# Graph layer summing ReLU edge messages per node, with residual output projection

A Trainium2 kernel in raw Bass, and a series of changes to it. Each change is traced through the code, then its result is given.

The kernel normalises node rows, multiplies them by split high and low weights, and stores K and Q rows in `k_table` and `q_table`. It then walks 208 groups of 512 edges, four to a body: each group loads its edges, a 48-row Q window and, but for group 0, gathered K rows, forms ReLU messages in `m_hi` and `m_lo`, and adds their sums per node into `ft`. Later bodies multiply finished blocks of `ft` by the output weights, add the output bias and the input rows, and store the result. The tensor, vector, scalar, GPSIMD and sync queues run concurrently and are ordered by explicit semaphores. Several buffers are reused: `q_parts` lies in `m_hi`, and `br_raw`, `out_x` and `result` lie in `pre`.

## The inputs

The reference program's inputs, by name, type and shape:

~~~text
x: float32 [6250, 256]
src: int32 [106250]
dst: int32 [106250]
edge_attr_256: float32 [106250, 256]
L0_gnn_Wq: float32 [256, 256]
L0_gnn_bq: float32 [256]
L0_gnn_Wk: float32 [256, 256]
L0_gnn_bk: float32 [256]
L0_gnn_We: float32 [256, 256]
L0_gnn_be: float32 [256]
L0_gnn_Wr: float32 [256, 256]
L0_gnn_br: float32 [256]
~~~

## The kernel

This version passes the check below. Parts that the changes do not touch are left out, as marked.

~~~python
import numpy as np
import concourse.bass as bass
from concourse import mybir
from contextlib import ExitStack
LANES = 128
NODES = 6250
EDGES = 106250
D = 256
HALVES = D // LANES
BLOCKS = 52
ROWS = BLOCKS * LANES
TILES = 4
GROUP = TILES * LANES
GROUPS = -(-EDGES // GROUP)
UNROLL = 4
BODIES = GROUPS // UNROLL
CHUNKS = 2
GPART = GROUPS // CHUNKS
WIN = 48
PASSES = -(-NODES // WIN)
NO_NODE = -1
EPS = 1e-5
NODE_BLOCKS = 50
NODE_PAIRS = NODE_BLOCKS // 2
FIRST_PAIRS = 2
PAIR_ORDER = tuple(range(FIRST_PAIRS, NODE_PAIRS)) + tuple(range(FIRST_PAIRS))
BLOCK_ORDER = tuple(2 * v + i for v in PAIR_ORDER for i in range(2))
EDGE_PAIRS = TILES // 2
ALL_PAIRS = NODE_PAIRS + EDGE_PAIRS
ALL_BLOCKS = 2 * ALL_PAIRS
NORM_PARTS = ((0, 4), (4, 8), (8, 16), (16, 28), (28, 40), (40, NODE_BLOCKS), (NODE_BLOCKS, ALL_BLOCKS))
NODE_PARTS = len(NORM_PARTS) - 1
FIRST_PAIR = tuple(a // 2 for a, _ in NORM_PARTS)
NRING = 4
FIRST_Q = NRING
Q_BODIES = NODE_BLOCKS - FIRST_Q
Q_SPAN = 2 * LANES - WIN
CLEAR_AHEAD = 2
CLEAR_BODIES = NODE_BLOCKS - CLEAR_AHEAD
BR_LO = 32
STATS_AHEAD = 8
STATS_OF_PAIR = (4, 4) + (3,) * 8 + (4, 3, 3)
POOL_FROM = 5
VECTOR_PAIRS = range(14, 20)
ROOT_STEPS = (None, 1, 3, 7, 13, 16, None)
INVERSE_STEPS = (None, 1, 4, 8, 14, 17, None)
LEAD = 2
WARM_TURNS = 40
WARM_BETWEEN = 8
WARM_LAST = 20
EMPTY_BLOCK = -(-NODES // LANES)
EMPTY_STEP = PAIR_ORDER.index(EMPTY_BLOCK // 2)
STATIC_BODIES = BODIES - 2
FIRST_IDX = STATIC_BODIES * UNROLL
OUT_LAG = 6
OUT_BODIES = BODIES - OUT_LAG
TAIL = tuple(range(OUT_BODIES, -(-NODES // LANES)))
OUT_SPAN = (OUT_LAG - 2) * LANES
LAST_TILES = -(-EDGES // LANES) - (GROUPS - 1) * TILES
# ... lines 60 to 63 left out
assert STATS_AHEAD + sum(STATS_OF_PAIR) == NODE_BLOCKS
assert EMPTY_BLOCK == NODE_BLOCKS - 1 and EMPTY_BLOCK % 2 == 1 and EMPTY_STEP < NODE_PAIRS - 1
assert GROUPS % UNROLL == 0 and GROUPS % CHUNKS == 0 and PASSES * WIN <= ROWS
def gnn_program(nc, x, dst_groups, dst_lanes, src_lanes, edges, Wq, bq, Wk, bk, We, be, Wr, br, out):
    F32, F32R = mybir.dt.float32, mybir.dt.float32r
    I32, I16, U32 = mybir.dt.int32, mybir.dt.int16, mybir.dt.uint32
    ALU, ACT, AX = mybir.AluOpType, mybir.ActivationFunctionType, mybir.AxisListType
    k_table = nc.dram_tensor("k_table", (EMPTY_BLOCK * LANES, D), F32, kind="Internal").ap()
    q_table = nc.dram_tensor("q_table", (2, NODE_BLOCKS * LANES, D), F32R, kind="Internal").ap()
    rel_table = nc.dram_tensor("rel_table", (GROUPS, GROUP), I16, kind="Internal").ap()
    range_table = nc.dram_tensor("range_table", (2, GROUPS), F32, kind="Internal").ap()
    x_blocks = x.rearrange("(b p) d -> b p d", p=LANES)
    out_blocks = out.rearrange("(b p) d -> b p d", p=LANES)
    k_blocks = k_table.rearrange("(b p) d -> b p d", p=LANES)
    q_blocks = q_table.rearrange("s (b p) d -> s b p d", p=LANES)
    ctx = ExitStack()
    with ctx:
        def sb(name, shape, dt):
            return ctx.enter_context(nc.sbuf_tensor(name, shape, dt))
        def pb(name, shape):
            return ctx.enter_context(nc.psum_tensor(name, shape, F32))
        def sem(name):
            return ctx.enter_context(nc.semaphore(name))
        ident = sb("ident", [LANES, LANES], F32)
        window_cols = sb("window_cols", [LANES, PASSES * WIN], I16)
        lane_wrap = sb("lane_wrap", [2 * WIN, 1], F32)
        nought = sb("nought", [LANES, 1], F32)
        lane_node = sb("lane_node", [2 * WIN, PASSES], F32)
        lane_raw = lane_node
        lane_id = sb("lane_id", [2 * WIN, 1], F32)
        src_idx = sb("src_idx", [LANES, GROUPS, TILES], I32)
        dst_idx = sb("dst_idx", [LANES, GROUPS, TILES], I32)
        rel_idx = sb("rel_idx", [LANES, GROUPS, TILES], F32)
        rel_g = sb("rel_g", [GPART, CHUNKS, GROUP], I16)
        top_g = sb("top_g", [GPART, CHUNKS], F32)
        low_g = sb("low_g", [GPART, CHUNKS], F32)
        win_g = sb("win_g", [GPART, CHUNKS], F32)
        ranges = sb("ranges", [LANES, 2, GROUPS], F32)
        spans = sb("spans", [LANES, GROUPS], F32)
        span = sb("span", [LANES, 1], F32)
        behind = sb("behind", [LANES, 1], F32)
        before = sb("before", [LANES, 1], F32)
        table_of = sb("table_of", [LANES, 1], F32)
        in_order = sb("in_order", [LANES, 1], F32)
        narrow = sb("narrow", [LANES, 1], F32)
        win_f = sb("win_f", [LANES, GROUPS], F32)
        win_tab = sb("win_tab", [LANES, GROUPS], I32)
        more_passes = sb("more_passes", [LANES, 1], I32)
        w_hi = sb("w_hi", [LANES, HALVES, 2 * D], F32R)
        w_lo = sb("w_lo", [LANES, HALVES, 2 * D], F32R)
        we_hi = sb("we_hi", [LANES, HALVES, D], F32R)
        we_lo = sb("we_lo", [LANES, HALVES, D], F32R)
        wr_hi = sb("wr_hi", [LANES, HALVES, D], F32R)
        wr_lo = sb("wr_lo", [LANES, HALVES, D], F32R)
        bq_hi = sb("bq_hi", [1, D], F32R)
        bq_lo = sb("bq_lo", [1, D], F32R)
        br_rows = sb("br_rows", [LANES, D], F32R)
        br_high = sb("br_high", [BR_LO + 1, D], F32R)
        bias_lanes = sb("bias_lanes", [LANES, LANES], F32R)
        stats = sb("stats", [LANES, ALL_BLOCKS, 6], F32)
        norm = sb("norm", [LANES, 6, ALL_BLOCKS], F32)
        minus_mean, diff, var, root, rstd, shift = (norm[:, i, :] for i in range(6))
        def norm_of(a, part):
            return a[:, NORM_PARTS[part][0]:NORM_PARTS[part][1]]
        def at(a, k):
            return a[:, k:k + 1]
        hn = sb("hn", [LANES, NRING, D], F32)
        hT_hi = sb("hT_hi", [LANES, NRING, D], F32R)
        hT_lo = sb("hT_lo", [LANES, NRING, D], F32R)
        ft = sb("ft", [LANES, HALVES, ROWS], F32)
        edge = sb("edge", [LANES, 4, HALVES, GROUP], F32)
        edge_hi = sb("edge_hi", [LANES, 2, HALVES, GROUP], F32R)
        edge_lo = sb("edge_lo", [LANES, 2, HALVES, GROUP], F32R)
        k_rows = sb("k_rows", [LANES, 4, TILES, D], F32)
        idx = sb("idx", [LANES, 4, TILES], I32)
        q_win = sb("q_win", [2 * WIN + 2, 4, D], F32R)
        rel_row = sb("rel_row", [2 * WIN, 4, GROUP], I16)
        pick = sb("pick", [2 * WIN + 2, 2, GROUP], F32R)
        send = sb("send", [LANES, 2, TILES, WIN], F32R)
        pre = sb("pre", [LANES, 2, TILES * D], F32)
        m_hi = sb("m_hi", [LANES, 2, TILES * D], F32R)
        m_lo = sb("m_lo", [LANES, 2, TILES * D], F32R)
        x_edge = edge[:, UNROLL - 1].rearrange("p h e -> p (h e)").rearrange("p (t d) -> p t d", d=D)
        x_all = ft[:].rearrange("p h r -> p (h r)").rearrange("p (b d) -> p b d", d=D)
        out_x = pre[:, 0].rearrange("p (s d) -> p s d", d=D)
        result = pre[:, 1].rearrange("p (s d) -> p s d", d=D)
        k_out = k_rows[:, 0:2].rearrange("p s t d -> p (s t d)").rearrange("p (v n) -> p v n", n=2 * D)
        q_parts = m_hi[:].rearrange("p s (b d) -> p b s d", d=D)
        dst_g = pre[0:GPART, 0, :].bitcast(I32).rearrange("p (c e) -> p c e", c=CHUNKS)
        w_raw = k_rows[:, 2].rearrange("p t d -> p (t d)").rearrange("p (h n) -> p h n", h=HALVES)
        we_raw = k_rows[:, 3, 0:HALVES]
        wr_raw = k_rows[:, 3, HALVES:2 * HALVES]
        sum_rows = sb("sum_rows", [LANES, 2, D], F32)
        bias_raw = sb("bias_raw", [1, 3, D], F32)
        br_raw = pre[:, 1, 0:D]
        xq, hq = hn[:, 0, :], hn[:, 1, :]
        q_next = hn[:, 2:4, :].bitcast(F32R)
        def pair_ring(own, more):
            own = own[:].rearrange("p (a b) d -> p a (b d)", a=2)
            more = more.rearrange("p (a n) -> p a n", a=2)
            return (own[:, 0], own[:, 1], more[:, 0], more[:, 1])
        pair_hi, pair_lo = pair_ring(hT_hi, m_lo[:, 0]), pair_ring(hT_lo, m_lo[:, 1])
        body_base, ahead = win_f, spans
        gap = rel_g[0:2 * WIN, 0, :]
        p_edge = pb("p_edge", [LANES, 2, TILES * D])
        p_tail = p_edge[:].rearrange("p s (v n) -> p (s v) n", v=2)
        p_sum = pb("p_sum", [LANES, 2, 512])
        p_turn = pb("p_turn", [LANES, 2, 512])
        p_res = p_turn[:, 1, 0:D]
        p_next = p_sum[:, 1, 0:D]
        p_first = p_edge[:].rearrange("p s (v n) -> p s v n", v=2)[:, :, :, 0:D]
        s_dst = sem("dst_loaded")
        s_lanes = sem("lanes_loaded")
        s_src = sem("source_numbers_loaded")
        s_wk = sem("k_weights_loaded")
        s_wload = sem("q_weights_and_biases_loaded")
        s_brload = sem("output_bias_loaded")
        s_eload = sem("edge_weights_loaded")
        s_range = sem("range_stored")
        s_ranges = sem("ranges_loaded")
        s_rel = sem("rel_stored")
        s_prep = sem("prep_step")
        s_tab = sem("window_table_ready")
        s_table = sem("function_table_loaded")
        s_klow = sem("k_weights_low_ready")
        s_wsplit = sem("node_weights_split")
        s_esplit = sem("edge_weights_split")
        s_zero = sem("zeroed")
        s_const = sem("constants_ready")
        s_later = sem("later_constants_ready")
        s_rsplit = sem("output_weights_split")
        s_blank = sem("bias_operands_blank")
        s_x = [sem(f"x_loaded_{c}") for c in range(NODE_PARTS)]
        s_xedge = sem("x_rows_of_first_edges_gathered")
        s_bias = sem("bias_rows_added")
        s_bhi = sem("bias_hi_ready")
        s_blo = sem("bias_lo_ready")
        s_bqrow = sem("bias_rows_in_q_windows")
        s_norm = sem("layernorm_step")
        s_var = sem("variance_ready")
        s_root = sem("deviation_ready")
        s_inv = sem("reciprocal_ready")
        s_mean = sem("means_ready")
        s_rstd = sem("rstd_ready")
        s_shift = sem("shift_ready")
        s_stats = sem("row_statistics_ready")
        s_cleared = sem("ft_blocks_cleared")
        s_unused = sem("unused_columns_cleared")
        s_hn0 = sem("hn_of_first_blocks_ready")
        s_hn1 = sem("hn_of_second_blocks_ready")
        s_hT = sem("h_transposed")
        s_hhi = sem("hT_hi_ready")
        s_hlo = sem("hT_lo_ready")
        s_kp = sem("k_product_done")
        s_qp = sem("q_product_done")
        s_kcopy = sem("k_copied")
        s_qhi = sem("q_hi_ready")
        s_qlo = sem("q_lo_ready")
        s_kstore = [sem(f"k_table_stored_{v}") for v in range(NRING)]
        s_qfirst = [sem(f"first_q_stored_{v}") for v in range(FIRST_PAIRS)]
        s_xq = sem("q_x_loaded")
        s_hq = sem("q_h_ready")
        s_hqT = sem("q_h_transposed")
        s_hqhi = sem("q_hT_hi_ready")
        s_hqlo = sem("q_hT_lo_ready")
        s_qnp = sem("next_q_product_done")
        s_qnhi = sem("next_q_hi_ready")
        s_qnlo = sem("next_q_lo_ready")
        s_qnext = sem("next_q_stored")
        s_edge = [sem(f"edge_loaded_{u}") for u in range(UNROLL)]
        s_row = [sem(f"rel_row_loaded_{u}") for u in range(UNROLL)]
        s_win = [sem(f"q_window_loaded_{u}") for u in range(UNROLL)]
        s_rows = [sem(f"k_rows_gathered_{u}") for u in range(UNROLL)]
        s_go = sem("gathers_may_start")
        s_wrote = sem("gather_descriptors_written")
        s_go_act = sem("scalar_may_go_on")
        s_idx = sem("idx_ready")
        s_ehi = sem("edge_hi_ready")
        s_elo = sem("edge_lo_ready")
        s_gap = sem("gap_ready")
        s_pick1 = sem("pick_rows_of_bias_set")
        s_pick = sem("pick_ready")
        s_send = sem("send_ready")
        s_prod = sem("edge_product_done")
        s_pre = sem("pre_ready")
        s_mhi = sem("m_hi_ready")
        s_mlo = sem("m_lo_ready")
        s_sum = sem("sum_done")
        s_part = sem("part_ready")
        s_turn = sem("part_transposed")
        s_ft = sem("ft_added")
        s_xo = sem("out_x_loaded")
        s_xtail = sem("tail_x_loaded")
        s_fhi = sem("ft_hi_ready")
        s_flo = sem("ft_lo_ready")
        s_outp = sem("out_product_done")
        s_fin = sem("out_ready")
        s_out = sem("out_stored")
        s_tail = sem("tail_stored")
        s_blank_sums = sem("sum_rows_blank")
        s_nought = sem("nought_ready")
        s_go_sp = sem("sync_may_go_on")
        def after(eng, semaphore, n):
            if isinstance(n, int) and n < 0:
                return
            eng.wait_ge(semaphore, n + 1)
        def k_stored(eng, i):
            if i < 0:
                return
            eng.wait_ge(s_kstore[i % NRING], 16 * (i // NRING + 1 + (1 if i == NODE_PAIRS - 1 else 0)))
        def one_block(blocks, b):
            if isinstance(b, int):
                return blocks[b]
            return blocks[bass.ds(b, 1)].rearrange("a p d -> (a p) d")
        def one(t, b):
            return t[:, bass.ds(b, 1), :].rearrange("p b d -> p (b d)")
        def visit(it, u):
            body, slot = it + u // UNROLL, u % UNROLL
            return body, slot, body * UNROLL + slot, body // BODIES, body % BODIES
        def window_start(eng, w, ps):
            if isinstance(ps, int) and ps == 0:
                return w
            return nc.s_assert_within(eng.snap(w + ps * WIN), 0, NODE_BLOCKS * LANES - WIN, skip_runtime_bounds_check_because=(
                "either there is one pass, or the window table is all zeros"))
        def passes_of(eng):
            eng.wait_ge(s_tab, 1)
            return eng.value_load(more_passes[0:1, 0:1], min_val=0, max_val=PASSES - 1) * BODIES + BODIES
        def pairs_of_passes(eng):
            eng.wait_ge(s_tab, 1)
            return eng.value_load(more_passes[0:1, 0:1], min_val=0, max_val=PASSES - 1) * (BODIES // 2) + BODIES // 2
        SPAN_STEPS = 2 * CHUNKS + 10
        REL_STEPS = SPAN_STEPS + 1 + CHUNKS
        PREP_STEPS = SPAN_STEPS + 4 + CHUNKS + 2
        def out_block(it):
            return (it + OUT_BODIES) % BODIES
        def k_place(i, j):
            if i == NODE_PAIRS - 1 and j == 1:
                return p_turn[:, 1, 0:D]
            return p_sum[:, i % 2, j * D:(j + 1) * D]
        def x_rows(k):
            return x_all[:, BLOCK_ORDER[k], :] if k < NODE_BLOCKS else x_edge[:, k - NODE_BLOCKS, :]
        block = ctx.enter_context(nc.Block())
        @block.sync
        def _(sp):
            def load_x(c):
                first, end = NORM_PARTS[c]
                for b0, b1 in ((first + FIRST_Q, min(end + FIRST_Q, NODE_BLOCKS)), (0, end - Q_BODIES)):
                    if b0 < b1:
                        sp.dma_start(x_all[:, b0:b1, :], x_blocks[b0:b1].rearrange("b p d -> p b d"))\
                            .then_inc(s_x[c], 16)
            def load_weight(w_ap, dst, loaded):
                sp.dma_start(dst, w_ap.rearrange("(h p) n -> p h n", p=LANES)).then_inc(loaded, 16)
            for c in range(5):
                load_x(c)
            for n, b_ap in enumerate((bq, bk, be)):
                sp.dma_start(bias_raw[:, n, :], b_ap.rearrange("(a n) -> a n", a=1)).then_inc(s_wload, 16)
            for row in (0, BR_LO):
                sp.dma_start(br_raw[row:row + 1, :], br.rearrange("(a n) -> a n", a=1)).then_inc(s_brload, 16)
            def store_k(i):
                v = PAIR_ORDER[i]
                if i == EMPTY_STEP:
                    after(sp, s_kcopy, 2 * i + 1)
                    sp.dma_start(k_blocks[2 * v], k_out[:, i % NRING, 0:D]).then_inc(s_kstore[i % NRING], 16)
                else:
                    after(sp, s_kcopy, 2 * i + 1)
                    sp.dma_start(k_blocks[2 * v:2 * v + 2].rearrange("b p d -> p b d"),
                                 k_out[:, i % NRING, :].rearrange("p (b d) -> p b d", d=D))\
                        .then_inc(s_kstore[i % NRING], 16)
            def store_first_q(v):
                after(sp, s_qhi, 2 * v + 1)
                after(sp, s_qlo, 2 * v + 1)
                for b in (2 * v, 2 * v + 1):
                    sp.dma_start(q_blocks[:, b].rearrange("s p d -> p s d").bitcast(F32),
                                 q_parts[:, b].bitcast(F32)).then_inc(s_qfirst[v], 16)
            def load_edge(it, u):
                body, slot, n, _, gb = visit(it, u)
                after(sp, s_elo, n - 4)
                g = gb * UNROLL + slot
                src = edges[g] if isinstance(g, int) else edges[bass.ds(g, 1)].rearrange("a p h e -> (a p) h e")
                sp.dma_start(edge[:, slot], src).then_inc(s_edge[slot], 16)
            for i in range(NODE_PAIRS):
                if i < NODE_PAIRS - 1:
                    store_k(i)
                if i == 2:
                    load_x(5)
                if i == 3:
                    load_weight(Wq, w_raw[:, :, D:2 * D], s_wload)
                if i == 4:
                    sp.dma_start(dst_g[:], dst_groups.rearrange("(p c) e -> p c e", c=CHUNKS)).then_inc(s_dst, 16)
                if i == 5:
                    load_weight(We, we_raw[:], s_eload)
                if i == 6:
                    load_weight(Wr, wr_raw[:], s_eload)
                if i == 8:
                    sp.dma_start(src_idx[:], src_lanes).then_inc(s_src, 16)
                if i == 10:
                    load_edge(0, 0)
                if i == 16:
                    sp.wait_ge(s_prep, 2 * CHUNKS)
                    sp.dma_start(range_table[0].rearrange("(p c) -> p c", c=CHUNKS), low_g[:]).then_inc(s_range, 16)
                    sp.dma_start(range_table[1].rearrange("(p c) -> p c", c=CHUNKS), top_g[:]).then_inc(s_range, 16)
                if i == 19:
                    sp.wait_ge(s_range, 32)
                    sp.dma_start(ranges[:], range_table.unsqueeze(0).to_broadcast([LANES, 2, GROUPS]))\
                        .then_inc(s_ranges, 16)
                if i == 14:
                    sp.dma_start(dst_idx[:], dst_lanes).then_inc(s_lanes, 16)
                if i == 18:
                    load_edge(0, 1)
                if i == 22:
                    load_edge(0, 2)
                if i == 21:
                    sp.wait_ge(s_blo, 2)
                    for n, part in enumerate((bq_hi, bq_lo)):
                        sp.dma_start(q_win[2 * WIN + n:2 * WIN + n + 1, :, :].bitcast(F32),
                                     part[:].bitcast(F32).unsqueeze(1).to_broadcast([1, UNROLL, D]))\
                            .then_inc(s_bqrow, 16)
            sp.wait_ge(s_prep, REL_STEPS)
            sp.dma_start(rel_table.rearrange("(p c) e -> p c e", c=CHUNKS), rel_g[:]).then_inc(s_rel, 16)
            def load_row(it, u):
                body, slot, n, _, gb = visit(it, u)
                after(sp, s_pick, n - 4)
                g = gb * UNROLL + slot
                sp.dma_start(rel_row[:, slot, :], rel_table[bass.ds(g, 1), :].to_broadcast([2 * WIN, GROUP]))\
                    .then_inc(s_row[slot], 16)
            def load_window(it, u):
                body, slot, n, ps, gb = visit(it, u)
                g = gb * UNROLL + slot
                w = sp.value_load(win_tab[0:1, bass.ds(g, 1)], min_val=0, max_val=NODES - WIN)
                w0 = window_start(sp, w, ps)
                after(sp, s_prod, n - 4)
                for s in range(2):
                    sp.dma_start(q_win[s * WIN:(s + 1) * WIN, slot, :].bitcast(F32),
                                 q_table[s, bass.ds(w0, WIN), :].bitcast(F32)).then_inc(s_win[slot], 16)
            def load_next_x(it):
                source = one_block(x_blocks, it + FIRST_Q)
                after(sp, s_hq, it - 1)
                sp.dma_start(xq, source).then_inc(s_xq, 16)
            def store_next_q(it):
                if isinstance(it, int):
                    target = q_blocks[:, it + FIRST_Q].rearrange("s p d -> p s d")
                else:
                    target = q_blocks[:, bass.ds(it + FIRST_Q, 1)].rearrange("s a p d -> (a p) s d")
                after(sp, s_qnhi, it)
                after(sp, s_qnlo, it)
                sp.dma_start(target.bitcast(F32), q_next.bitcast(F32)).then_inc(s_qnext, 16)
            bodies = passes_of(sp)
            store_first_q(0)
            sp.wait_ge(s_hT, ALL_PAIRS)
            load_next_x(0)
            sp.wait_ge(s_rel, 16)
            for u in range(2):
                load_row(0, u)
            store_first_q(1)
            sp.wait_ge(s_qfirst[0], 16 * 2)
            for u in range(2):
                load_window(0, u)
            load_row(0, 2)
            load_window(0, 2)
            load_edge(0, 3)
            load_row(0, 3)
            load_window(0, 3)
            def load_tail_x():
                for t, b in enumerate(TAIL):
                    sp.dma_start(out_x[:, 1 + t, :], x_blocks[b]).then_inc(s_xtail, 16)
            def load_out_x(it):
                source = one_block(x_blocks, out_block(it))
                after(sp, s_fin, it - 1)
                sp.dma_start(out_x[:, 0, :], source).then_inc(s_xo, 16)
            def store_out(it):
                target = one_block(out_blocks, out_block(it))
                after(sp, s_fin, it)
                sp.dma_start(target, result[:, 0, :]).then_inc(s_out, 16)
            def loads(it):
                if not isinstance(it, int):
                    sp.wait_ge(s_qnext, (it - 2) * 16)
                elif it > 2:
                    sp.wait_ge(s_qnext, (min(it, Q_BODIES + 2) - 2) * 16)
                for u in range(UNROLL):
                    if u == 1 and (not isinstance(it, int) or it > 1):
                        store_next_q(it - 2)
                    load_edge(it, u)
                    load_row(it, u)
                    load_window(it, u)
                    if u == 2 and (not isinstance(it, int) or it < Q_BODIES):
                        load_next_x(it)
                    if u == 3:
                        if not isinstance(it, int) or it > 1:
                            store_out(it - 2)
                        load_out_x(it - 1)
            def later_loads(it):
                for u in range(UNROLL):
                    load_edge(it, u)
                    load_row(it, u)
                    load_window(it, u)
                    if u == 3:
                        store_out(it - 2)
                        load_out_x(it - 1)
            sp.wait_ge(s_qfirst[1], 16 * 2)
            for it in range(1, Q_BODIES + 2):
                loads(it)
            load_tail_x()
            sp.wait_ge(s_qnext, Q_BODIES * 16)
            for it in range(Q_BODIES + 2, STATIC_BODIES):
                later_loads(it)
            with sp.Fori(STATIC_BODIES, bodies) as it:
                later_loads(it)
            store_out(bodies - 2)
            load_out_x(bodies - 1)
            store_out(bodies - 1)
            for t, b in enumerate(TAIL):
                sp.wait_ge(s_fin, bodies + t + 1)
                sp.dma_start(out_blocks[b], result[:, 1 + t, :]).then_inc(s_tail, 16)
            sp.wait_ge(s_out, bodies * 16)
            sp.sem_inc(s_go_sp, 1)
            sp.wait_ge(s_tail, 16 * len(TAIL))
        @block.gpsimd
        def _(pool):
            linked = [0]
            def link(ins):
                linked[0] += 1
                ins.then_inc(s_norm, 1)
                pool.wait_ge(s_norm, linked[0])
            nc.gpsimd.memset(ident[:], 0.0).then_inc(s_zero, 1)
            nc.gpsimd.iota(lane_raw[:], pattern=[[WIN, PASSES]], base=0, channel_multiplier=1,
                           allow_small_or_imprecise_dtypes=True).then_inc(s_const, 1)
            nc.gpsimd.iota(lane_id[:], pattern=[[0, 1]], base=0, channel_multiplier=1,
                           allow_small_or_imprecise_dtypes=True).then_inc(s_const, 1)
            pool.wait_ge(s_zero, 1)
            nc.gpsimd.affine_select(out=ident[:], in_=ident[:], compare_op=ALU.not_equal, fill=1.0, base=0,
                                    pattern=[[-1, LANES]], channel_multiplier=1).then_inc(s_const, 1)
            nc.gpsimd.memset(x_all[:, NODE_BLOCKS:BLOCKS, :], 0.0).then_inc(s_unused, 1)
            nc.gpsimd.iota(window_cols[:], pattern=[[1, PASSES * WIN]], base=0, channel_multiplier=0,
                           allow_small_or_imprecise_dtypes=True).then_inc(s_later, 1)
            def mean(part):
                blocks = slice(*NORM_PARTS[part])
                m = norm_of(minus_mean, part)
                pool.wait_ge(s_stats, NORM_PARTS[part][1])
                link(nc.gpsimd.tensor_tensor(m, stats[:, blocks, 1], stats[:, blocks, 4], ALU.add))
                nc.gpsimd.tensor_scalar(m, m, -0.5, None, ALU.mult).then_inc(s_mean, 1)
            def variance(part):
                blocks = slice(*NORM_PARTS[part])
                d, v = (norm_of(a, part) for a in (diff, var))
                link(nc.gpsimd.tensor_tensor(d, stats[:, blocks, 1], stats[:, blocks, 4], ALU.subtract))
                link(nc.gpsimd.tensor_tensor(d, d, d, ALU.mult))
                link(nc.gpsimd.tensor_scalar(d, d, D / 4.0, None, ALU.mult))
                link(nc.gpsimd.tensor_tensor(v, stats[:, blocks, 2], stats[:, blocks, 5], ALU.add))
                link(nc.gpsimd.tensor_tensor(v, d, v, ALU.add))
                nc.gpsimd.tensor_scalar(v, v, 1.0 / D, EPS, ALU.mult, ALU.add).then_inc(s_var, 1)
            def refine(part):
                d, v, r = (norm_of(a, part) for a in (diff, var, rstd))
                pool.wait_ge(s_var, part + 1)
                pool.wait_ge(s_inv, part + 1)
                link(nc.gpsimd.tensor_tensor(d, r, r, ALU.mult))
                link(nc.gpsimd.tensor_tensor(d, d, v, ALU.mult))
# ... lines 519 to 624 left out
        def _(act):
            def deviation(part):
                act.wait_ge(s_var, part + 1)
                nc.scalar.activation(norm_of(root, part), norm_of(var, part), ACT.Sqrt).then_inc(s_root, 1)
# ... lines 629 to 633 left out
            def centre(i, j):
                k = 2 * i + j
                act.wait_ge(s_mean, max(p for p, f in enumerate(FIRST_PAIR) if f <= i) + 1)
                after(act, s_hT, i - 2)
                nc.scalar.activation(hn[:, k % NRING, :], x_rows(k), ACT.Relu,
                                     bias=at(minus_mean, k)).then_inc((s_hn0, s_hn1)[j], 1)
            def h_hi(i):
                after(act, s_hT, i)
                after(act, s_kp, i - NRING)
                nc.scalar.activation(pair_hi[i % NRING], p_turn[:, i % 2, :], ACT.Copy).then_inc(s_hhi, 1)
# ... lines 644 to 666 left out
            def first_q_high(v):
                after(act, s_qp, v)
                for j in range(2):
                    nc.scalar.activation(q_parts[:, 2 * v + j, 0], p_first[:, v, j], ACT.Copy,
                                         scale=at(rstd, BLOCK_ORDER.index(2 * v + j))).then_inc(s_qhi, 1)
            def copy_idx(it, u):
                _, slot, n, _, gb = visit(it, u)
                nc.scalar.copy(idx[:, slot, :], src_idx[:, bass.ds(gb * UNROLL + slot, 1), :]
                               .rearrange("p a t -> p (a t)")).then_inc(s_idx, 1)
            def edge_high(it, u):
                body, slot, n, _, _ = visit(it, u)
                act.wait_ge(s_edge[slot], 16 * (body + 1))
                after(act, s_prod, n - 2)
                nc.scalar.activation(edge_hi[:, slot % 2], edge[:, slot], ACT.Copy).then_inc(s_ehi, 1)
# ... lines 681 to 726 left out
            def message_high(it, u, tiles=TILES):
                _, slot, n, _, _ = visit(it, u)
                cols = slice(0, tiles * D)
                after(act, s_pre, n)
                nc.scalar.activation(m_hi[:, slot % 2, cols], p_edge[:, slot % 2, cols], ACT.Relu).then_inc(s_mhi, 1)
            def take_sum(it, u):
                _, slot, n, _, _ = visit(it, u)
                after(act, s_sum, n)
                after(act, s_turn, n - 2)
                nc.scalar.activation(sum_rows[0:WIN, slot % 2, :], p_sum[0:WIN, 0, 0:D], ACT.Copy)\
                    .then_inc(s_part, 1)
            def ft_high(it):
# ... lines 739 to 745 left out
            def next_h(it):
                after(act, s_hqT, it - 1)
                act.wait_ge(s_xq, (it + 1) * 16)
                if not isinstance(it, int):
                    act.sem_inc(s_go_act, 1)
                nc.scalar.activation(hq, xq, ACT.Relu, bias=shift[:, bass.ds(it, 1)],
                                     scale=rstd[:, bass.ds(it, 1)]).then_inc(s_hq, 1)
            def next_h_high(it):
                after(act, s_hqT, it)
                after(act, s_qnp, it - 1)
                nc.scalar.activation(hT_hi[:, 1, :], p_next, ACT.Copy).then_inc(s_hqhi, 1)
            def next_q_high(it):
                after(act, s_qnp, it)
                if not (isinstance(it, int) and it == 0):
                    act.wait_ge(s_qnext, it * 16)
                nc.scalar.activation(q_next[:, 0, :], p_next, ACT.Copy).then_inc(s_qnhi, 1)
            def output_bias_high():
                act.wait_ge(s_brload, 16 * 2)
                act.wait_ge(s_blank, 4)
                nc.scalar.activation(br_rows[0:1, :], br_raw[0:1, :], ACT.Copy).then_inc(s_bhi, 1)
                nc.scalar.activation(br_high[BR_LO:BR_LO + 1, :], br_raw[BR_LO:BR_LO + 1, :], ACT.Copy)\
                    .then_inc(s_bhi, 1)
            def steps(it, first=False, q=False):
# ... lines 769 to 800 left out
            def tail_high(t):
                b = TAIL[t]
                nc.scalar.activation(hT_hi[:, 1 + t, :].rearrange("p (h n) -> p h n", h=HALVES),
                                     ft[:, :, b * LANES:(b + 1) * LANES], ACT.Copy).then_inc(s_fhi, 1)
# ... lines 805 to 829 left out
        def _(dve):
            linked = [0]
            def link(ins):
                linked[0] += 1
                ins.then_inc(s_prep, 1)
                dve.wait_ge(s_prep, linked[0])
# ... lines 836 to 843 left out
            def stats_done(i):
                return STATS_AHEAD + sum(STATS_OF_PAIR[:i])
            def inverse(part):
                dve.wait_ge(s_root, part + 1)
                nc.vector.reciprocal(norm_of(rstd, part), norm_of(root, part)).then_inc(s_inv, 1)
# ... lines 849 to 857 left out
            def h_lo(i):
                after(dve, s_hhi, i)
                after(dve, s_kp, i - NRING)
                nc.vector.tensor_tensor(pair_lo[i % NRING], p_turn[:, i % 2, :], pair_hi[i % NRING].bitcast(F32),
                                        ALU.subtract).then_inc(s_hlo, 1)
# ... lines 863 to 893 left out
            def group_starts():
                nc.vector.scalar_tensor_tensor(win_g[:], low_g[:], float(NODES - WIN),
                                               narrow[0:GPART, :].to_broadcast([GPART, CHUNKS]),
                                               ALU.min, ALU.mult).then_inc(s_prep, 1)
            def group_nodes(c):
                dve.wait_ge(s_prep, SPAN_STEPS + 1)
                nc.vector.tensor_tensor(rel_g[:, c, :], dst_g[:, c, :], win_g[:, c:c + 1].to_broadcast([GPART, GROUP]),
                                        ALU.subtract).then_inc(s_prep, 1)
            def window_table():
                dve.wait_ge(s_prep, PREP_STEPS - 1)
                nc.vector.tensor_tensor(lane_node[:], lane_raw[:], lane_wrap[:].to_broadcast([2 * WIN, PASSES]),
                                        ALU.subtract).then_inc(s_prep, 1)
                dve.wait_ge(s_prep, PREP_STEPS)
                dve.sem_inc(s_tab, 1)
            nc.vector.memset(nought[:], 0.0).then_inc(s_nought, 1)
            nc.vector.memset(sum_rows[:], 0.0).then_inc(s_blank_sums, 1)
            nc.vector.memset(pick[2 * WIN:2 * WIN + 2, :, :].bitcast(F32), 1.0).then_inc(s_pick1, 1)
            for k in range(NORM_PARTS[0][1]):
# ... lines 912 to 968 left out
            def edge_low(it, u):
                body, slot, n, _, _ = visit(it, u)
                after(dve, s_ehi, n)
                nc.vector.tensor_tensor(edge_lo[:, slot % 2], edge[:, slot], edge_hi[:, slot % 2].bitcast(F32),
                                        ALU.subtract).then_inc(s_elo, 1)
# ... lines 974 to 1002 left out
            def window_of(it, u):
                _, slot, _, ps, gb = visit(it, u)
                w = dve.value_load(win_tab[0:1, bass.ds(gb * UNROLL + slot, 1)], min_val=0, max_val=NODES - WIN)
                return window_start(dve, w, ps)
            def add_sum(it, u, w0):
                _, slot, n, _, _ = visit(it, u)
                after(dve, s_turn, n)
                window = ft[:, :, bass.ds(w0, WIN)]
                turned = p_turn[:, 0, 0:D].rearrange("p (h n) -> p h n", h=HALVES)[:, :, 0:WIN]
                nc.vector.tensor_tensor(window, window, turned, ALU.add).then_inc(s_ft, 1)
# ... lines 1013 to 1020 left out
            def finish(it):
                after(dve, s_outp, it)
                dve.wait_ge(s_xo, (it + 1) * 16)
                if not (isinstance(it, int) and it == 0):
                    dve.wait_ge(s_out, it * 16)
                nc.vector.tensor_tensor(result[:, 0, :], p_res, out_x[:, 0, :], ALU.add).then_inc(s_fin, 1)
            def next_h_low(it):
                after(dve, s_hqhi, it)
                after(dve, s_qnp, it - 1)
                nc.vector.tensor_tensor(hT_lo[:, 1, :], p_next, hT_hi[:, 1, :].bitcast(F32), ALU.subtract)\
                    .then_inc(s_hqlo, 1)
            def next_q_low(it):
                after(dve, s_qnhi, it)
                nc.vector.tensor_tensor(q_next[:, 1, :], p_next, q_next[:, 0, :].bitcast(F32), ALU.subtract)\
                    .then_inc(s_qnlo, 1)
            def clear(b, blocks=1):
                nc.vector.memset(ft[:, :, b * LANES:(b + blocks) * LANES], 0.0).then_inc(s_cleared, 1)
            def output_bias_low():
                dve.wait_ge(s_bhi, 3)
                nc.vector.tensor_tensor(br_rows[BR_LO:BR_LO + 1, :], br_raw[BR_LO:BR_LO + 1, :],
                                        br_high[BR_LO:BR_LO + 1, :].bitcast(F32), ALU.subtract).then_inc(s_blo, 1)
            def steps(it, first=False, q=False):
# ... lines 1043 to 1134 left out
        def _(pe):
            def split_product(target, a_hi, a_lo, b_hi, b_lo, start=True, stop=True):
                for h in range(HALVES):
                    for n, (a, b) in enumerate(((a_hi, b_hi), (a_hi, b_lo), (a_lo, b_hi))):
                        ins = nc.tensor.matmul(target, a(h), b[:, h, :], start=(start and h == 0 and n == 0),
                                               stop=(stop and h == HALVES - 1 and n == 2))
                return ins
            wk_hi, wk_lo = w_hi[:, :, 0:D], w_lo[:, :, 0:D]
            wq_hi, wq_lo = w_hi[:, :, D:2 * D], w_lo[:, :, D:2 * D]
            def turned(t, u):
                return lambda h: t[:, u, h * LANES:(h + 1) * LANES]
            def turned_pair(ring, i, j):
                return lambda h: ring[i % NRING][:, j * D + h * LANES:j * D + (h + 1) * LANES]
# ... lines 1148 to 1166 left out
            def first_q_product(v):
                i = PAIR_ORDER.index(v)
                for j in range(2):
                    ins = split_product(p_first[:, v, j], turned_pair(pair_hi, i, j), turned_pair(pair_lo, i, j),
                                        wq_hi, wq_lo)
                ins.then_inc(s_qp, 1)
            pe.wait_ge(s_const, 3)
            def turn_ident(times, bank=p_edge):
                for _ in range(times):
                    nc.tensor.transpose(bank[:, 0, 0:LANES], ident[:], ident[:])
# ... lines 1177 to 1209 left out
            def turn_part(it, u):
# ... lines 1211 to 1213 left out
                for h in range(HALVES):
                    ins = nc.tensor.transpose(p_turn[:, 0, h * LANES:(h + 1) * LANES],
                                              sum_rows[:, slot % 2, h * LANES:(h + 1) * LANES], ident[:])
                ins.then_inc(s_turn, 1)
            def window_sum(it, u, tiles=TILES):
# ... lines 1219 to 1227 left out
            def out_product(target, u):
                nc.tensor.matmul(target, bias_lanes[:], br_rows[:], start=True, stop=False)
                return split_product(target, turned(hT_hi, u), turned(hT_lo, u), wr_hi, wr_lo, start=False)
# ... lines 1231 to 1237 left out
            def next_q_product(it):
                after(pe, s_hqhi, it)
                after(pe, s_hqlo, it)
                split_product(p_next, turned(hT_hi, 1), turned(hT_lo, 1), wq_hi, wq_lo).then_inc(s_qnp, 1)
            def emit(it):
                after(pe, s_fhi, it)
                after(pe, s_flo, it)
                after(pe, s_fin, it - 1)
                out_product(p_res, 0).then_inc(s_outp, 1)
# ... lines 1247 to 1276 left out
            def tail_product(t):
                pe.wait_ge(s_flo, bodies + t + 1)
                out_product(p_tail[:, t, 0:D], 1 + t).then_inc(s_outp, 1)
# ... lines 1280 to 1299 left out
def kernel(x, src, dst, edge_attr_256, L0_gnn_Wq, L0_gnn_bq, L0_gnn_Wk, L0_gnn_bk, L0_gnn_We, L0_gnn_be,
# ... lines 1301 to 1324 left out
    args = [nc.dram_tensor(name, a.shape, mybir.dt.from_np(a.dtype), kind="ExternalInput").ap()
            for name, a in arrays.items()]
    out = nc.dram_tensor("out_rows", (ROWS, D), mybir.dt.float32, kind="ExternalOutput").ap()
# ... lines 1328 to 1331 left out
~~~

## The check

Each version is built for the chip and then run in the instruction-level simulator with its race detector on. The run must end, and the outputs must be finite and agree with the reference within bounds. A version can fail by a data race (a PSUM bank conflict among them), a semaphore race, a deadlock, NaN or inf, wrong values, a read of memory that it has not written, or a refusal by the build. The simulator fills memory that was never written with NaN and refuses most reads of bytes that still belong to an earlier tile.

## Change 1, to the kernel above

~~~diff
--- before.py
+++ after.py
@@ -421,6 +421,7 @@
             load_row(0, 2)
             load_window(0, 2)
             load_edge(0, 3)
+            store_first_q(1)
             load_row(0, 3)
             load_window(0, 3)
             def load_tail_x():
~~~

The change adds a second call of `store_first_q(1)` after `load_edge(0, 3)`, keeping the earlier call and the wait on `s_qfirst[1]`. Two things are to be checked: whether `s_qfirst[1]` at 32 still means that every transfer counted on it has landed in `q_table`, and whether all reads of `q_parts` by these stores end before `message_high` writes the same bytes of `m_hi`.

Each call of `store_first_q(1)` issues two transfers, for b = 2 and b = 3, so two calls bring `s_qfirst[1]` to 64 while the wait asks for 32. Sixteen engines finish independently, and eight of them posting four increments each already make 32. The second call waits only for `s_qhi` and `s_qlo` at 4, which the first call has seen. Between the calls the sync queue waits on `s_qfirst[0]`, never on `s_qfirst[1]`.

So the second transfer into `q_blocks[:, 2]` is issued with the first unconfirmed. Of the order within one engine's queue, the Trainium skill's DMA page guarantees only that an earlier descriptor has finished reading, not writing, when a later one completes. The two writes of `q_table` race. While `q_parts` is unchanged both carry the same bytes, so that pair alone would leave the same rows.

The reads of `q_parts` are a second fault: the repeated store follows `load_window(0, 0)`, so group 0's loads do not order it before `message_high(0, 0)` overwrites columns 512 to 1023. It is met later, because that write needs group 0's window landed and its product formed.

Verdict: it fails with a data race.

Result: the version failed with a data race.

~~~text
RaceCondition: Single-core race (core 0)
WRITE(q_table) without proper synchronization with prior op WRITE(q_table) that updates first_q_stored_1 to 16, but this WRITE only waited on first_q_stored_1 >= 0. Both are SDMA packets (numbered per (queue, engine) ring, over the whole run, in the order their producers registered them): prior is packets on HWDGE queue of SP (qSPDynamicHW) engines 0,1,2,3,4,5,6,7,8,9,10,11,12,13,14,15 (#56 on engine 0); current is packets on HWDGE queue of SP (qSPDynamicHW) engines 0,1,2,3,4,5,6,7,8,9,10,11,12,13,14,15 (#66 on engine 0): same ring (engine 0), but no packet from #56 up to (not including) #66 c [cut]
[cut]
~~~

## Change 2, to the kernel above

~~~diff
--- before.py
+++ after.py
@@ -317,6 +317,7 @@
                 load_x(c)
             for n, b_ap in enumerate((bq, bk, be)):
                 sp.dma_start(bias_raw[:, n, :], b_ap.rearrange("(a n) -> a n", a=1)).then_inc(s_wload, 16)
+            sp.wait_ge(s_blank_sums, 1)
             for row in (0, BR_LO):
                 sp.dma_start(br_raw[row:row + 1, :], br.rearrange("(a n) -> a n", a=1)).then_inc(s_brload, 16)
             def store_k(i):
~~~

The change makes the sync queue wait for `s_blank_sums` to reach 1 before it loads the two rows of `br_raw`, which stays in `pre`. Two things are to be checked: whether the `memset` that raises `s_blank_sums` is reached without needing any later sync-queue work, and whether the rows of `br_raw` stay intact in `pre` until `output_bias_high` and `output_bias_low` have read them.

Outside its helper functions, the vector queue's first printed instructions are `nc.vector.memset(nought[:], 0.0)` and `nc.vector.memset(sum_rows[:], 0.0)`, and the second raises `s_blank_sums` by 1. Neither stands behind a wait, and neither touches a buffer that the sync queue has filled. Ahead of the new wait the sync queue has only issued `load_x(0)` to `load_x(4)` and the three `bias_raw` rows. The count of 1 therefore arrives without any later sync work, and no circle forms.

`br_raw` is `pre[:, 1, 0:D]`. `output_bias_high` waits for `s_brload` at 32, which is the two transfers of 16 in full, so a later start of the loads delays the reader with them. `output_bias_low` waits for `s_bhi` at 3, and the two activations raise that count by 1 each.

The same columns serve as `result[:, 0, :]`, written by `finish`. `finish(0)` waits for `s_outp` at 1, raised by `emit(0)`, whose `out_product` multiplies by the `br_rows` that these two functions fill. `dst_g` and `out_x` lie in slot 0 of `pre`, and the three tail blocks use columns from 256 up. The `memset` covers `sum_rows` alone, and the change takes away no wait, so the bias rows stay intact as in the kernel above.

Verdict: it passes the check.

Result: the version passed the check.

## Change 3, to the kernel above

~~~diff
--- before.py
+++ after.py
@@ -155,7 +155,7 @@
         wr_raw = k_rows[:, 3, HALVES:2 * HALVES]
         sum_rows = sb("sum_rows", [LANES, 2, D], F32)
         bias_raw = sb("bias_raw", [1, 3, D], F32)
-        br_raw = pre[:, 1, 0:D]
+        br_raw = sum_rows[:, 0, :]
         xq, hq = hn[:, 0, :], hn[:, 1, :]
         q_next = hn[:, 2:4, :].bitcast(F32R)
         def pair_ring(own, more):
@@ -414,13 +414,13 @@
             sp.wait_ge(s_rel, 16)
             for u in range(2):
                 load_row(0, u)
-            store_first_q(1)
             sp.wait_ge(s_qfirst[0], 16 * 2)
             for u in range(2):
                 load_window(0, u)
             load_row(0, 2)
             load_window(0, 2)
             load_edge(0, 3)
+            store_first_q(1)
             load_row(0, 3)
             load_window(0, 3)
             def load_tail_x():
~~~

The change places `br_raw` in slot 0 of `sum_rows` instead of in `pre`, and issues `store_first_q(1)` after `load_edge(0, 3)`. Two things are to be checked: whether the `store_first_q(1)` transfers finish reading `q_parts` before `message_high` writes those bytes of `m_hi`, and whether the loads of `br_raw` are ordered after the `memset` of `sum_rows`.

`store_first_q(1)` reads columns 512 to 1023 of both slots of `m_hi`, and `message_high(0, 0)` writes all 1024 columns of slot 0 after waiting on `s_pre`. The store now stands behind `load_window(0, 0)` on the sync rings, so the landing of group 0's loads no longer shows that its reads have ended. This place is a fault, but it lies far into the run, after the node phase and group 0's product.

`br_raw` is now `sum_rows[:, 0, :]`. On the sync queue the loads into rows 0 and `BR_LO` follow `load_x(0)` to `load_x(4)` and three bias rows, and that whole stretch contains no wait. On the vector queue `nc.vector.memset(sum_rows[:], 0.0)` is the second instruction printed outside the helper functions and covers all 128 rows of both slots. It raises `s_blank_sums`, and the sync queue does not wait for that before the loads.

The two queues are independent, so the load of row 0 and the `memset` write the same bytes in no fixed order. When the `memset` comes second, the bias row is zeroed. This write-write race on `sum_rows` stands at the kernel's start and is met first.

Verdict: it fails with a data race.

Result: the version failed with a data race.

~~~text
RaceCondition: Single-core race (core 0)
WRITE(sum_rows) without proper synchronization with prior op WRITE(sum_rows) which is DVE instruction #2, but this WRITE is only synchronized with DVE instructions through #0. The current op is SDMA packets on HWDGE queue of SP (qSPDynamicHW) engines 0 (#8 on engine 0).
Prior Instruction I-12454 : DVE Memset out=[dt.float32@sum_rows_set:[[512, 128], [1, 512]]] mode=Const constant=0  update:S[sum_rows_blank]++1
Current Instruction I-60 :  SP DMACopy out=[dt.float32@sum_rows_set:[[512, 1], [1, 256]]] in=[dt.float32@in_br_set:[[256, 1], [1, 256]]] queue=qSPDynamicHW mode=Copy oob_is_err=True cce_op=AluOpType.bypass single_packet=False ant_dge_precooked=True  update:S[output_bias_loaded]+=16
~~~
